# DMA semaphore wait targets in the tile loop rewritten in terms of the loop turn, which is passed to every engine's tile body

A Trainium2 kernel in raw Bass, reviewed for correctness before it was run.

## The reference

~~~python
import numpy as np
import jax
import jax.numpy as jnp
def _softmax(x, axis=-1):
    return jax.nn.softmax(x, axis=axis)
def _gelu(x):
    return jax.nn.gelu(x, approximate=True)
def _silu(x):
    return jax.nn.silu(x)
def _sigmoid(x):
    return jax.nn.sigmoid(x)
def _layernorm(x, axis=-1, eps=1e-05):
    m = jnp.mean(x, axis=axis, keepdims=True)
    v = jnp.var(x, axis=axis, keepdims=True)
    return (x - m) / jnp.sqrt(v + eps)
def _scatter_add(tgt, idx, src, axis=0):
    return tgt.at[idx].add(src)
def _segment_sum(src, seg, n):
    return jax.ops.segment_sum(src, seg, n)
kernel_name = 'mk_adaln_ffn_d1_seqx_r4_35b4e8'
def setup_inputs(seed: int=0):
    np.random.seed(seed)
    _w = jnp.asarray
    def _rec_inputs():
        import jax
        import jax.numpy as jnp
        _rk = jax.random.key(seed)
        x = -0.000125 + 0.9999 * jax.random.normal(jax.random.fold_in(_rk, 1), (128, 64, 1024), jnp.float32)
        _lenS = 64 - jax.random.randint(jax.random.fold_in(_rk, 7), (128,), 0, max(1, 64 // 4) + 1, jnp.int32)
        _lenS2 = 64 - jax.random.randint(jax.random.fold_in(_rk, 8), (128,), 0, max(1, 64 // 4) + 1, jnp.int32)
        cond_128 = 0.0061147 + 1.02565 * jax.random.normal(jax.random.fold_in(_rk, 11), (128, 128), jnp.float32)
        return (x, cond_128)
    x, cond_128 = _rec_inputs()
    def _L0_cond_setup():
        import jax, jax.numpy as jnp
        import numpy as np
        K = 8
        T = 1.0
        D_EMBD = 128
        IN_C = 64
        OUT_C = 64
        BS = 32
        H = 1024
        HID = 128
        key = jax.random.key(seed)
        ks = jax.random.split(key, 10)
        s = lambda fan_in: 1.0 / np.sqrt(fan_in)
        return {'x': jax.random.normal(ks[0], (BS, IN_C, H), dtype=jnp.float32), 'embedding': jax.random.normal(ks[1], (BS, D_EMBD), dtype=jnp.float32), 'W0': jax.random.normal(ks[2], (D_EMBD, HID), dtype=jnp.float32) * s(D_EMBD), 'b0': jnp.zeros((HID,), dtype=jnp.float32), 'W1': jax.random.normal(ks[3], (HID, HID), dtype=jnp.float32) * s(HID), 'b1': jnp.zeros((HID,), dtype=jnp.float32), 'W2': jax.random.normal(ks[4], (HID, K), dtype=jnp.float32) * s(HID), 'b2': jnp.zeros((K,), dtype=jnp.float32), 'weight': jax.random.normal(ks[5], (K, OUT_C, IN_C, 1), dtype=jnp.float32) * s(IN_C), 'bias_k': jax.random.normal(ks[6], (K, OUT_C), dtype=jnp.float32) * 0.1}
    _L0_cond_all = _L0_cond_setup()
    _L0_cond_in = {k: v for k, v in _L0_cond_all.items() if k in ('W0', 'b0', 'W1', 'b1', 'W2', 'b2', 'weight', 'bias_k')}
    del _L0_cond_all
    def _L0_ffn_setup():
        import jax, jax.numpy as jnp
        import numpy as np
        R = 16
        NUM_EXPERTS = 8
        TOP_K = 2
        LORA_ALPHA = 32
        SCALING = LORA_ALPHA / R
        key = jax.random.key(seed)
        ks = jax.random.split(key, 6)
        d_in, d_out = (1024, 1024)
        x = jax.random.normal(ks[0], (4, 512, d_in), dtype=jnp.float32)
        W_base = jax.random.normal(ks[1], (d_out, d_in), dtype=jnp.float32) * 0.02
        b_base = jax.random.normal(ks[2], (d_out,), dtype=jnp.float32) * 0.02
        W_router = jax.random.normal(ks[3], (NUM_EXPERTS, d_in), dtype=jnp.float32) * 0.01
        A = jax.random.normal(ks[4], (NUM_EXPERTS, R, d_in), dtype=jnp.float32) * 0.02
        B = jax.random.normal(ks[5], (NUM_EXPERTS, d_out, R), dtype=jnp.float32) * 0.02
        return {'x': x, 'W_base': W_base, 'b_base': b_base, 'W_router': W_router, 'A': A, 'B': B}
    _L0_ffn_all = _L0_ffn_setup()
    _L0_ffn_in = {k: v for k, v in _L0_ffn_all.items() if k in ('W_base', 'b_base', 'W_router', 'A', 'B')}
    del _L0_ffn_all
    return {'x': x, 'cond_128': cond_128, 'L0_cond_W0': _L0_cond_in['W0'], 'L0_cond_b0': _L0_cond_in['b0'], 'L0_cond_W1': _L0_cond_in['W1'], 'L0_cond_b1': _L0_cond_in['b1'], 'L0_cond_W2': _L0_cond_in['W2'], 'L0_cond_b2': _L0_cond_in['b2'], 'L0_cond_weight': _L0_cond_in['weight'], 'L0_cond_bias_k': _L0_cond_in['bias_k'], 'L0_ffn_W_base': _L0_ffn_in['W_base'], 'L0_ffn_b_base': _L0_ffn_in['b_base'], 'L0_ffn_W_router': _L0_ffn_in['W_router'], 'L0_ffn_A': _L0_ffn_in['A'], 'L0_ffn_B': _L0_ffn_in['B']}
def reference(x, cond_128, L0_cond_W0, L0_cond_b0, L0_cond_W1, L0_cond_b1, L0_cond_W2, L0_cond_b2, L0_cond_weight, L0_cond_bias_k, L0_ffn_W_base, L0_ffn_b_base, L0_ffn_W_router, L0_ffn_A, L0_ffn_B):
    import jax
    import jax.numpy as jnp
    def _L0_cond_ref(x, embedding, W0, b0, W1, b1, W2, b2, weight, bias_k):
        import jax, jax.numpy as jnp
        import numpy as np
        K = 8
        T = 1.0
        D_EMBD = 128
        IN_C = 64
        OUT_C = 64
        BS = 32
        H = 1024
        HID = 128
        h = jax.nn.gelu(embedding @ W0 + b0, approximate=False)
        h = jax.nn.gelu(h @ W1 + b1, approximate=False)
        att = jax.nn.softmax((h @ W2 + b2) / T, axis=-1)
        agg_w = jnp.einsum('bk,koi->boi', att, weight[..., 0])
        agg_b = att @ bias_k
        out = jnp.einsum('boi,bih->boh', agg_w, x) + agg_b[:, :, None]
        return out
    def _L0_ffn_ref(x, W_base, b_base, W_router, A, B):
        import jax, jax.numpy as jnp
        import numpy as np
        R = 16
        NUM_EXPERTS = 8
        TOP_K = 2
        LORA_ALPHA = 32
        SCALING = LORA_ALPHA / R
        orig_shape = x.shape
        d_in = x.shape[-1]
        x_flat = x.reshape(-1, d_in)
        logits = x_flat @ W_router.T
        probs = jax.nn.softmax(logits, axis=-1)
        topk_probs, topk_idx = jax.lax.top_k(probs, TOP_K)
        topk_probs = topk_probs / jnp.sum(topk_probs, axis=-1, keepdims=True)
        onehot = jax.nn.one_hot(topk_idx, NUM_EXPERTS, dtype=x.dtype)
        combine = jnp.einsum('nk,nke->ne', topk_probs, onehot)
        h = jnp.einsum('nd,erd->ner', x_flat, A)
        hw = h * combine[:, :, None]
        expert_out = jnp.einsum('ner,eor->no', hw, B) * SCALING
        base_out = x_flat @ W_base.T + b_base
        out = base_out + expert_out
        return out.reshape(*orig_shape[:-1], W_base.shape[0])
    x = x + _L0_ffn_ref(_L0_cond_ref(x, cond_128, L0_cond_W0, L0_cond_b0, L0_cond_W1, L0_cond_b1, L0_cond_W2, L0_cond_b2, L0_cond_weight, L0_cond_bias_k), L0_ffn_W_base, L0_ffn_b_base, L0_ffn_W_router, L0_ffn_A, L0_ffn_B)
    return x
_drawn_inputs = setup_inputs
def setup_inputs(seed=0):
    import zlib
    import numpy as np
    out = dict(_drawn_inputs(seed))
    spreads = {'L0_cond_b0': (0.0, 0.778), 'L0_cond_b1': (0.0, 0.466), 'L0_cond_b2': (0.0, 0.446)}
    factors = {'L0_ffn_b_base': 2.874}
    for name, (base, spread) in spreads.items():
        noise = np.random.default_rng([zlib.crc32(name.encode()), seed]).standard_normal(out[name].shape)
        drawn = base * np.exp(spread * noise) if base else spread * noise
        out[name] = jnp.asarray(drawn.astype(out[name].dtype))
    for name, factor in factors.items():
        out[name] = (out[name] * factor).astype(out[name].dtype)
    return out
~~~

## The kernel before

This version passed the check below.

~~~python
from contextlib import ExitStack
import numpy as np
import concourse.bass as bass
from concourse import mybir
ALU = mybir.AluOpType
ACT = mybir.ActivationFunctionType
F32 = mybir.dt.float32
F32R = mybir.dt.float32r
U32 = mybir.dt.uint32
AX_X = mybir.AxisListType.X
P = 128
BATCH, CH, D = 128, 64, 1024
HID = 128
KERNELS = 8
EXPERTS, RANK = 8, 16
ER = EXPERTS * RANK
PAIR = P // CH
TILES = BATCH // PAIR
DC = D // P
HALF = 512
AR = ER + EXPERTS
SLOTS = 4
STAGE = 4
O_BANK = HALF // TILES
LORA_SCALE = 2.0
C_IDENT, C_PAIR, C_PARITY, C_IOTA, C_DIAG, C_END = 0, 128, 192, 208, 224, 352
def shape_constants():
    c = np.zeros((P, C_END), np.float32)
    b = np.arange(P)
    c[b, C_IDENT + b] = 1.0
    c[b, C_PAIR + b // PAIR] = 1.0
    for par in range(PAIR):
        c[b % PAIR == par, C_PARITY + par * KERNELS:C_PARITY + (par + 1) * KERNELS] = 1.0
    c[:, C_IOTA:C_IOTA + EXPERTS] = np.arange(EXPERTS)
    c[:, C_IOTA + EXPERTS:C_DIAG] = np.arange(EXPERTS)
    for s in range(PAIR):
        c[s * CH:(s + 1) * CH, C_DIAG + s * CH:C_DIAG + (s + 1) * CH] = 1.0
    return c
def build(nc, x, condT, w0, b0, w1, b1, w2, b2, mix_w, mix_b, wT, b_base, arT, bT, consts, out):
    x_tiles = x.rearrange("(t p) h -> t p h", p=P)
    out_tiles = out.rearrange("(t p) h -> t p h", p=P)
    wT_chunks = wT.rearrange("(c p) n -> c p n", p=P)
    agg_b_dram = nc.dram_tensor("agg_b_rows", (BATCH, CH), F32, kind="Internal").ap()
    with ExitStack() as ctx:
        def sb(name, shape, dt=F32):
            return ctx.enter_context(nc.sbuf_tensor(name, shape, dt))
        def sem(name):
            return ctx.enter_context(nc.semaphore(name))
        w_hi = sb("w_hi", [P, DC, D], F32R)
        w_lo = sb("w_lo", [P, DC, D], F32R)
        ar_hi = sb("ar_hi", [P, DC, AR], F32R)
        ar_lo = sb("ar_lo", [P, DC, AR], F32R)
        b_hi = sb("b_hi", [P, D], F32R)
        b_lo = sb("b_lo", [P, D], F32R)
        agg_w = sb("agg_w", [P, TILES, CH])
        agg_b = sb("agg_b", [P, TILES * P])
        bias_out = sb("bias_out", [P, D])
        x_sb = sb("x_sb", [P, SLOTS, D])
        x_hi = sb("x_hi", [P, D], F32R)
        x_lo = sb("x_lo", [P, D], F32R)
        mix_hi = sb("mix_hi", [P, P], F32R)
        mix_lo = sb("mix_lo", [P, P], F32R)
        mix_pair = sb("mix_pair", [P, CH])
        mix_f32 = sb("mix_f32", [P, P])
        y_sb = sb("y_sb", [P, D])
        y_hi = sb("y_hi", [P, 2, D], F32R)
        y_lo = sb("y_lo", [P, 2, D], F32R)
        top_val = sb("top_val", [P, 8])
        logits_sb = sb("logits_sb", [P, EXPERTS])
        top_gap = sb("top_gap", [P, 1])
        top_idx = sb("top_idx", [P, 8], U32)
        picked = sb("picked", [P, 2, EXPERTS])
        ratio = sb("ratio", [P, 1])
        half_sum = sb("half_sum", [P, 1])
        first_w = sb("first_w", [P, 1])
        expert_w = sb("expert_w", [P, EXPERTS])
        hw = sb("hw", [P, ER])
        hwT_hi = sb("hwT_hi", [P, P], F32R)
        hwT_lo = sb("hwT_lo", [P, P], F32R)
        w_stage = sb("w_stage", [P, STAGE, DC * AR])
        mixw = agg_b[0:PAIR * KERNELS, :].rearrange("p (o n) -> p o n", o=CH)
        consts_sb = sb("consts_sb", [P, C_END])
        condT_sb = sb("condT_sb", [P, BATCH])
        w0_sb = sb("w0_sb", [P, HID])
        w1_sb = sb("w1_sb", [P, HID])
        w2_sb = sb("w2_sb", [P, KERNELS])
        b0_sb = sb("b0_sb", [P, 1])
        b1_sb = sb("b1_sb", [P, 1])
        b2_sb = sb("b2_sb", [P, KERNELS])
        mix_b_sb = sb("mix_b_sb", [KERNELS, CH])
        h1T = sb("h1T", [P, BATCH])
        h2T = sb("h2T", [P, BATCH])
        score = sb("score", [P, KERNELS])
        neg_max = sb("neg_max", [P, 1])
        score_exp = sb("score_exp", [P, KERNELS])
        exp_sum = sb("exp_sum", [P, 1])
        exp_inv = sb("exp_inv", [P, 1])
        att = sb("att", [P, KERNELS])
        att_par = sb("att_par", [P, PAIR * KERNELS])
        attT = sb("attT", [KERNELS, BATCH])
        attT_par = sb("attT_par", [PAIR * KERNELS, TILES])
        agg_b_rows = sb("agg_b_rows_sb", [P, CH])
        ident = consts_sb[:, C_IDENT:C_IDENT + P]
        pair_sel = consts_sb[:, C_PAIR:C_PAIR + TILES]
        parity = consts_sb[:, C_PARITY:C_PARITY + PAIR * KERNELS]
        diagonal = consts_sb[:, C_DIAG:C_END].rearrange("p (s o) -> p s o", s=PAIR)
        expert_no = consts_sb[:, C_IOTA:C_DIAG].rearrange("p (s e) -> p s e", s=2)
        ps_out = ctx.enter_context(nc.psum_tensor("ps_out", [P, 2, D], F32))
        ps_y = ctx.enter_context(nc.psum_tensor("ps_y", [P, D], F32))
        ps_ar = ctx.enter_context(nc.psum_tensor("ps_ar", [P, HALF], F32))
        ps_hwT = ctx.enter_context(nc.psum_tensor("ps_hwT", [P, HALF], F32))
        ps_agg = [ps_out[:, g // 2, g % 2 * HALF:(g % 2 + 1) * HALF] for g in range(4)]
        consts_in = sem("consts_in")
        cond_in = sem("cond_in")
        mixw_in = sem("mixw_in")
        w_in = [sem(f"w_in{s}") for s in range(STAGE)]
        bias_out_in = sem("bias_out_in")
        cond_mm = sem("cond_mm")
        gelu_done = sem("gelu_done")
        att_step = sem("att_step")
        score_exped = sem("score_exped")
        agg_mm = sem("agg_mm")
        agg_done = sem("agg_done")
        agg_b_out = sem("agg_b_out")
        agg_b_in = [sem("agg_b_in_first"), sem("agg_b_in_rest")]
        w_hi_done = sem("w_hi_done")
        w_lo_done = sem("w_lo_done")
        x_in = [sem(f"x_in{s}") for s in range(SLOTS)]
        stored = [sem(f"stored{s}") for s in range(SLOTS)]
        x_hi_done = sem("x_hi_done")
        x_lo_done = sem("x_lo_done")
        x_biased = sem("x_biased")
        mix_step = sem("mix_step")
        mix_done = sem("mix_done")
        y_mm = sem("y_mm")
        y_summed = sem("y_summed")
        y_hi_done = sem("y_hi_done")
        y_lo_done = sem("y_lo_done")
        ar_mm = sem("ar_mm")
        ratio_done = sem("ratio_done")
        routed = sem("routed")
        hw_done = sem("hw_done")
        hwT_mm = sem("hwT_mm")
        hwT_hi_done = sem("hwT_hi_done")
        hwT_lo_done = sem("hwT_lo_done")
        out_mm = sem("out_mm")
        out_done = sem("out_done")
        OUT_CREDIT = 2
        ROUTE_STEPS = 8
        MIX_STEPS = 3
        arT_cols = arT.rearrange("(c p) n -> p c n", p=P)
        weights = [(wT_chunks[c], w_hi[:, c, :], w_lo[:, c, :]) for c in range(DC)]
        weights += [(arT_cols, ar_hi[:].rearrange("p c n -> p (c n)"), ar_lo[:].rearrange("p c n -> p (c n)")),
                    (bT, b_hi[:], b_lo[:])]
        def staged(n):
            return w_stage[:, n % STAGE, 0:DC * AR if n == DC else D]
        def over_tiles(eng, tile):
            with eng.Fori(0, TILES // SLOTS - 1) as turn:
                for s in range(SLOTS):
                    tile(turn * SLOTS + s, s, SLOTS)
            for s in range(SLOTS):
                tile(TILES - SLOTS + s, s, SLOTS - 1 - s)
        def load_count(t, s):
            return (t - s) * (16 // SLOTS) + 16
        block = ctx.enter_context(nc.Block())
        @block.sync
        def _(sp):
            for s in range(2):
                sp.dma_start(x_sb[:, s, :], x_tiles[s]).then_inc(x_in[s], 16)
            for n, (src, _, _) in enumerate(weights):
                if n == STAGE:
                    for s in range(2, SLOTS):
                        sp.dma_start(x_sb[:, s, :], x_tiles[s]).then_inc(x_in[s], 16)
                if n >= STAGE:
                    sp.wait_ge(w_lo_done, n - STAGE + 1)
                dst = staged(n)
                if n == DC:
                    dst = dst.rearrange("p (c n) -> p c n", c=DC)
                sp.dma_start(dst, src).then_inc(w_in[n % STAGE], 16)
            def tile(t, s, ahead):
                sp.wait_ge(out_done, t + 1 + OUT_CREDIT)
                sp.dma_start(out_tiles[t], x_sb[:, s, :]).then_inc(stored[s], 16)
                if ahead >= SLOTS:
                    sp.wait_ge(stored[s], load_count(t, s))
                    sp.dma_start(x_sb[:, s, :], x_tiles[t + SLOTS]).then_inc(x_in[s], 16)
            over_tiles(sp, tile)
            for s in range(SLOTS):
                sp.wait_ge(stored[s], 16 * (TILES // SLOTS))
        @block.tensor
        def _(pe):
            def split_products(dst, terms, first, last):
                for n, (stat, mov) in enumerate(terms):
                    mm = nc.tensor.matmul(dst, stat, mov, start=first and n == 0,
                                          stop=last and n == len(terms) - 1)
                return mm
            def y_products():
                for c in range(DC):
                    cols = slice(c * P, (c + 1) * P)
                    mm = split_products(ps_y[:, cols], [
                        (x_hi[:, cols], mix_hi[:]), (x_hi[:, cols], mix_lo[:]),
                        (x_lo[:, cols], mix_hi[:])], True, True)
                mm.then_inc(y_mm, 1)
            pe.wait_ge(cond_in, 16 * 7)
            nc.tensor.matmul(ps_ar[:, 0:BATCH], w0_sb[:], condT_sb[:], start=True, stop=True).then_inc(cond_mm, 1)
            pe.wait_ge(gelu_done, 1)
            nc.tensor.matmul(ps_hwT[:, 0:BATCH], w1_sb[:], h1T[:], start=True, stop=True).then_inc(cond_mm, 1)
            pe.wait_ge(gelu_done, 2)
            nc.tensor.matmul(ps_ar[:, 0:KERNELS], h2T[:], w2_sb[:], start=True, stop=True).then_inc(cond_mm, 1)
            pe.wait_ge(consts_in, 32)
            pe.wait_ge(att_step, 5)
            nc.tensor.matmul(ps_hwT[0:PAIR * KERNELS, 0:TILES], att_par[:], pair_sel, start=True, stop=True).then_inc(cond_mm, 1)
            nc.tensor.matmul(ps_ar[0:KERNELS, 0:BATCH], att[:], ident, start=True, stop=True).then_inc(cond_mm, 1)
            pe.wait_ge(att_step, 6)
            pe.wait_ge(mixw_in, 16)
            for g in range(CH // O_BANK):
                if g >= 4:
                    pe.wait_ge(agg_done, g - 3)
                for j in range(O_BANK):
                    mm = nc.tensor.matmul(ps_agg[g % 4][:, j * TILES:(j + 1) * TILES],
                                          mixw[:, g * O_BANK + j, :], attT_par[:], start=True, stop=True)
                mm.then_inc(agg_mm, 1)
                if g == 0:
                    pe.wait_ge(att_step, 7)
                    nc.tensor.matmul(ps_hwT[:, P:P + CH], attT[:], mix_b_sb[:], start=True, stop=True).then_inc(cond_mm, 1)
            pe.wait_ge(x_hi_done, 1)
            pe.wait_ge(x_lo_done, 1)
            pe.wait_ge(mix_done, 1)
            y_products()
            pe.wait_ge(w_hi_done, len(weights))
            pe.wait_ge(w_lo_done, len(weights))
            def tile(t, s, ahead):
                u = s % 2
                if ahead >= 1:
                    pe.wait_ge(x_hi_done, t + 2)
                    pe.wait_ge(x_lo_done, t + 2)
                    pe.wait_ge(mix_done, t + 2)
                    pe.wait_ge(y_summed, t + 1)
                    y_products()
                pe.wait_ge(y_hi_done, t + 1)
                pe.wait_ge(y_lo_done, t + 1)
                pe.wait_ge(out_done, t + 1)
                for c in range(DC):
                    cols = slice(c * P, (c + 1) * P)
                    hi, lo = y_hi[:, u, cols], y_lo[:, u, cols]
                    split_products(ps_out[:, u, 0:HALF], [
                        (hi, w_hi[:, c, 0:HALF]), (hi, w_lo[:, c, 0:HALF])], c == 0, False)
                    split_products(ps_ar[:, 0:AR], [
                        (hi, ar_hi[:, c, :]), (hi, ar_lo[:, c, :])], c == 0, False)
                    split_products(ps_out[:, u, 0:HALF], [(lo, w_hi[:, c, 0:HALF])], False, False)
                    mm = split_products(ps_ar[:, 0:AR], [(lo, ar_hi[:, c, :])], False, c == DC - 1)
                mm.then_inc(ar_mm, 1)
                for c in range(DC):
                    cols = slice(c * P, (c + 1) * P)
                    hi, lo = y_hi[:, u, cols], y_lo[:, u, cols]
                    if c == DC - 2:
                        pe.wait_ge(hw_done, t + 1)
                        nc.tensor.transpose(ps_hwT[:, 0:P], hw[:], ident).then_inc(hwT_mm, 1)
                    split_products(ps_out[:, u, HALF:D], [
                        (hi, w_hi[:, c, HALF:D]), (hi, w_lo[:, c, HALF:D]),
                        (lo, w_hi[:, c, HALF:D])], c == 0, False)
                pe.wait_ge(hwT_hi_done, t + 1)
                for n in range(2):
                    half = slice(n * HALF, (n + 1) * HALF)
                    split_products(ps_out[:, u, half], [(hwT_hi[:], b_hi[:, half]), (hwT_hi[:], b_lo[:, half])],
                                   False, False)
                pe.wait_ge(hwT_lo_done, t + 1)
                for n in range(2):
                    half = slice(n * HALF, (n + 1) * HALF)
                    mm = split_products(ps_out[:, u, half], [(hwT_lo[:], b_hi[:, half])], False, True)
                mm.then_inc(out_mm, 1)
            over_tiles(pe, tile)
        @block.scalar
        def _(act):
            act.dma_start(condT_sb[:], condT).then_inc(cond_in, 16)
            act.dma_start(w0_sb[:], w0).then_inc(cond_in, 16)
            act.dma_start(b0_sb[:], b0).then_inc(cond_in, 16)
            act.dma_start(w1_sb[:], w1).then_inc(cond_in, 16)
            act.dma_start(b1_sb[:], b1).then_inc(cond_in, 16)
            act.dma_start(w2_sb[:], w2).then_inc(cond_in, 16)
            act.dma_start(mix_b_sb[:], mix_b).then_inc(cond_in, 16)
            act.dma_start(b2_sb[:], b2.partition_broadcast(P)).then_inc(consts_in, 16)
            act.dma_start(consts_sb[:], consts).then_inc(consts_in, 16)
            act.dma_start(mixw, mix_w).then_inc(mixw_in, 16)
            act.dma_start(bias_out[:], b_base.partition_broadcast(P)).then_inc(bias_out_in, 16)
            act.wait_ge(cond_mm, 1)
            nc.scalar.activation(h1T[:], ps_ar[:, 0:BATCH], ACT.Gelu, bias=b0_sb[:, 0:1]).then_inc(gelu_done, 1)
            act.wait_ge(cond_mm, 2)
            nc.scalar.activation(h2T[:], ps_hwT[:, 0:BATCH], ACT.Gelu, bias=b1_sb[:, 0:1]).then_inc(gelu_done, 1)
            act.wait_ge(att_step, 2)
            nc.scalar.activation(score_exp[:], score[:], ACT.Exp, bias=neg_max[:, 0:1],
                                 accum_out=exp_sum[:, 0:1]).then_inc(score_exped, 1)
            def split_weight(n):
                act.wait_ge(w_in[n % STAGE], 16 * (n // STAGE + 1))
                nc.scalar.copy(weights[n][1], staged(n)).then_inc(w_hi_done, 1)
            act.wait_ge(att_step, 8)
            act.dma_start(agg_b_dram, agg_b_rows[:]).then_inc(agg_b_out, 16)
            act.wait_ge(x_in[0], 16)
            nc.scalar.copy(x_hi[:], x_sb[:, 0, :]).then_inc(x_hi_done, 1)
            for n in range(2):
                split_weight(n)
            act.wait_ge(agg_b_out, 16)
            act.wait_ge(agg_mm, CH // O_BANK)
            agg_b_flat = agg_b_dram.rearrange("b c -> (b c)")
            first = SLOTS * P
            act.dma_start(agg_b[:, 0:first], agg_b_flat[0:first].partition_broadcast(P)).then_inc(agg_b_in[0], 16)
            act.dma_start(agg_b[:, first:], agg_b_flat[first:].partition_broadcast(P)).then_inc(agg_b_in[1], 16)
            for n in range(2, 6):
                split_weight(n)
            act.wait_ge(y_summed, 1)
            nc.scalar.copy(y_hi[:, 0, :], y_sb[:]).then_inc(y_hi_done, 1)
            act.wait_ge(x_in[1], 16)
            act.wait_ge(y_mm, 1)
            nc.scalar.copy(x_hi[:], x_sb[:, 1, :]).then_inc(x_hi_done, 1)
            for n in range(6, len(weights)):
                split_weight(n)
            def tile(t, s, ahead):
                if ahead >= 1:
                    act.wait_ge(y_summed, t + 2)
                    nc.scalar.copy(y_hi[:, (s + 1) % 2, :], y_sb[:]).then_inc(y_hi_done, 1)
                if ahead >= 2:
                    n = (s + 2) % SLOTS
                    act.wait_ge(x_in[n], load_count(t + 2, n))
                    act.wait_ge(y_mm, t + 2)
                    nc.scalar.copy(x_hi[:], x_sb[:, n, :]).then_inc(x_hi_done, 1)
                act.wait_ge(routed, ROUTE_STEPS * t + 3)
                nc.scalar.activation(ratio[:], top_gap[:], ACT.Exp).then_inc(ratio_done, 1)
                act.wait_ge(hwT_mm, t + 1)
                nc.scalar.copy(hwT_hi[:], ps_hwT[:, 0:P]).then_inc(hwT_hi_done, 1)
            over_tiles(act, tile)
        @block.gpsimd
        def _(pool):
            def split_weight(n):
                pool.wait_ge(w_hi_done, n + 1)
                nc.gpsimd.tensor_tensor(weights[n][2], staged(n), weights[n][1].bitcast(F32),
                                        ALU.subtract).then_inc(w_lo_done, 1)
            def mix_parts(t):
                nc.gpsimd.tensor_copy(mix_pair[:], agg_w[:, t, :]).then_inc(mix_step, 1)
                blocks = mix_pair[:].unsqueeze(1).to_broadcast([P, PAIR, CH])
                pool.wait_ge(mix_step, MIX_STEPS * t + 1)
                for part in (mix_f32, mix_hi):
                    nc.gpsimd.tensor_tensor(part[:].rearrange("p (s o) -> p s o", s=PAIR), blocks, diagonal,
                                            ALU.mult).then_inc(mix_step, 1)
                pool.wait_ge(mix_step, MIX_STEPS * t + 3)
                nc.gpsimd.tensor_tensor(mix_lo[:], mix_f32[:], mix_hi[:].bitcast(F32),
                                        ALU.subtract).then_inc(mix_done, 1)
            for n in range(2):
                split_weight(n)
            pool.wait_ge(consts_in, 32)
            pool.wait_ge(agg_done, CH // O_BANK)
            mix_parts(0)
            for n in range(2, 6):
                split_weight(n)
            pool.wait_ge(y_mm, 1)
            mix_parts(1)
            for n in range(6, len(weights)):
                split_weight(n)
            pool.wait_ge(bias_out_in, 16)
            pool.wait_ge(x_hi_done, 1)
            pool.wait_ge(x_lo_done, 1)
            nc.gpsimd.tensor_tensor(x_sb[:, 0, :], x_sb[:, 0, :], bias_out[:], ALU.add).then_inc(x_biased, 1)
            def tile(t, s, ahead):
                if ahead >= 2:
                    pool.wait_ge(y_mm, t + 2)
                    mix_parts(t + 2)
                if ahead >= 1:
                    n = (s + 1) % SLOTS
                    pool.wait_ge(x_hi_done, t + 2)
                    pool.wait_ge(x_lo_done, t + 2)
                    nc.gpsimd.tensor_tensor(x_sb[:, n, :], x_sb[:, n, :], bias_out[:],
                                            ALU.add).then_inc(x_biased, 1)
            over_tiles(pool, tile)
        @block.vector
        def _(dve):
            dve.wait_ge(cond_mm, 3)
            dve.wait_ge(consts_in, 32)
            nc.vector.tensor_tensor(score[:], ps_ar[:, 0:KERNELS], b2_sb[:], ALU.add).then_inc(att_step, 1)
            dve.wait_ge(att_step, 1)
            nc.vector.tensor_reduce(neg_max[:], score[:], AX_X, ALU.max, negate=True).then_inc(att_step, 1)
            dve.wait_ge(score_exped, 1)
            nc.vector.reciprocal(exp_inv[:], exp_sum[:]).then_inc(att_step, 1)
            dve.wait_ge(att_step, 3)
            nc.vector.tensor_scalar(att[:], score_exp[:], exp_inv[:, 0:1], None, ALU.mult).then_inc(att_step, 1)
            dve.wait_ge(att_step, 4)
            nc.vector.tensor_tensor(att_par[:].rearrange("p (s k) -> p s k", s=PAIR),
                                    att[:].unsqueeze(1).to_broadcast([P, PAIR, KERNELS]),
                                    parity.rearrange("p (s k) -> p s k", s=PAIR), ALU.mult).then_inc(att_step, 1)
            dve.wait_ge(cond_mm, 4)
            nc.vector.tensor_copy(attT_par[:], ps_hwT[0:PAIR * KERNELS, 0:TILES]).then_inc(att_step, 1)
            dve.wait_ge(cond_mm, 5)
            nc.vector.tensor_copy(attT[:], ps_ar[0:KERNELS, 0:BATCH]).then_inc(att_step, 1)
            dve.wait_ge(cond_mm, 6)
            nc.vector.tensor_copy(agg_b_rows[:], ps_hwT[:, P:P + CH]).then_inc(att_step, 1)
            def x_low(slot):
                nc.vector.tensor_tensor(x_lo[:], x_sb[:, slot, :], x_hi[:].bitcast(F32),
                                        ALU.subtract).then_inc(x_lo_done, 1)
            def y_sum(t):
                nc.vector.tensor_tensor(
                    y_sb[:].rearrange("p (c n) -> p c n", c=DC), ps_y[:].rearrange("p (c n) -> p c n", c=DC),
                    agg_b[:, bass.ts(t, P)].unsqueeze(1).to_broadcast([P, DC, P]), ALU.add).then_inc(y_summed, 1)
            def y_low(u):
                nc.vector.tensor_tensor(y_lo[:, u, :], y_sb[:], y_hi[:, u, :].bitcast(F32),
                                        ALU.subtract).then_inc(y_lo_done, 1)
            for g in range(CH // O_BANK):
                if g == 1:
                    dve.wait_ge(x_hi_done, 1)
                    x_low(0)
                dve.wait_ge(agg_mm, g + 1)
                nc.vector.tensor_copy(agg_w[:, :, g * O_BANK:(g + 1) * O_BANK].rearrange("p t o -> p o t"),
                                      ps_agg[g % 4].rearrange("p (o t) -> p o t", o=O_BANK)).then_inc(agg_done, 1)
            dve.wait_ge(y_mm, 1)
            dve.wait_ge(agg_b_in[0], 16)
            y_sum(0)
            dve.wait_ge(y_hi_done, 1)
            y_low(0)
            dve.wait_ge(x_hi_done, 2)
            x_low(1)
            dve.wait_ge(agg_b_in[1], 16)
            nc.vector.memset(half_sum[:], 0.0).then_inc(out_done, OUT_CREDIT)
            def tile(t, s, ahead):
                u = s % 2
                if ahead >= 1:
                    dve.wait_ge(y_mm, t + 2)
                    dve.wait_ge(y_lo_done, t + 1)
                    y_sum(t + 1)
                    dve.wait_ge(y_hi_done, t + 2)
                    y_low(1 - u)
                if ahead >= 2:
                    dve.wait_ge(x_hi_done, t + 3)
                    x_low((s + 2) % SLOTS)
                step = ROUTE_STEPS * t
                logits = ps_ar[:, ER:AR]
                dve.wait_ge(ar_mm, t + 1)
                nc.vector.tensor_copy(logits_sb[:], logits).then_inc(routed, 1)
                nc.vector.max(top_val[:], logits).then_inc(routed, 1)
                dve.wait_ge(routed, step + 2)
                nc.vector.tensor_tensor(top_gap[:], top_val[:, 1:2], top_val[:, 0:1],
                                        ALU.subtract).then_inc(routed, 1)
                nc.vector.max_index(top_idx[:], top_val[:], logits_sb[:]).then_inc(routed, 1)
                dve.wait_ge(routed, step + 4)
                nc.vector.tensor_tensor(picked[:], expert_no,
                                        top_idx[:, 0:2].unsqueeze(2).to_broadcast([P, 2, EXPERTS]),
                                        ALU.is_equal).then_inc(routed, 1)
                dve.wait_ge(ratio_done, t + 1)
                nc.vector.tensor_scalar(half_sum[:], ratio[:], 1.0 / LORA_SCALE, 1.0 / LORA_SCALE,
                                        ALU.mult, ALU.add).then_inc(routed, 1)
                dve.wait_ge(routed, step + 5)
                nc.vector.scalar_tensor_tensor(expert_w[:], picked[:, 1, :], ratio[:, 0:1], picked[:, 0, :],
                                               ALU.mult, ALU.add).then_inc(routed, 1)
                dve.wait_ge(routed, step + 6)
                nc.vector.reciprocal(first_w[:], half_sum[:]).then_inc(routed, 1)
                dve.wait_ge(routed, step + 8)
                nc.vector.scalar_tensor_tensor(
                    hw[:].rearrange("p (e r) -> p e r", e=EXPERTS),
                    ps_ar[:, 0:ER].rearrange("p (e r) -> p e r", e=EXPERTS), first_w[:, 0:1],
                    expert_w[:].unsqueeze(2).to_broadcast([P, EXPERTS, RANK]), ALU.mult, ALU.mult).then_inc(hw_done, 1)
                dve.wait_ge(hwT_hi_done, t + 1)
                nc.vector.tensor_tensor(hwT_lo[:], ps_hwT[:, 0:P], hwT_hi[:].bitcast(F32),
                                        ALU.subtract).then_inc(hwT_lo_done, 1)
                dve.wait_ge(out_mm, t + 1)
                dve.wait_ge(x_biased, t + 1)
                nc.vector.tensor_tensor(x_sb[:, s, :], ps_out[:, u, :], x_sb[:, s, :], ALU.add).then_inc(out_done, 1)
            over_tiles(dve, tile)
def kernel(x, cond_128, L0_cond_W0, L0_cond_b0, L0_cond_W1, L0_cond_b1, L0_cond_W2, L0_cond_b2,
           L0_cond_weight, L0_cond_bias_k, L0_ffn_W_base, L0_ffn_b_base, L0_ffn_W_router, L0_ffn_A, L0_ffn_B):
    import concourse.bacc as bacc
    from concourse.bass_utils import run_bass_kernel_spmd
    def lay(a):
        return np.ascontiguousarray(a)
    x = np.asarray(x)
    mix = np.asarray(L0_cond_weight)[..., 0]
    mix_w = np.zeros((PAIR, KERNELS, CH, PAIR, CH), mix.dtype)
    for par in range(PAIR):
        mix_w[par, :, :, par, :] = mix
    ar = np.concatenate([np.asarray(L0_ffn_A).reshape(ER, D), np.asarray(L0_ffn_W_router)], axis=0)
    arrays = {
        "x": lay(x.reshape(BATCH * CH, D)),
        "condT": lay(np.asarray(cond_128).T),
        "w0": lay(L0_cond_W0), "b0": lay(np.asarray(L0_cond_b0).reshape(HID, 1)),
        "w1": lay(L0_cond_W1), "b1": lay(np.asarray(L0_cond_b1).reshape(HID, 1)),
        "w2": lay(L0_cond_W2), "b2": lay(L0_cond_b2),
        "mix_w": lay(mix_w.reshape(PAIR * KERNELS, CH, P)), "mix_b": lay(L0_cond_bias_k),
        "wT": lay(np.asarray(L0_ffn_W_base).T), "b_base": lay(L0_ffn_b_base),
        "arT": lay(ar.T),
        "bT": lay(np.asarray(L0_ffn_B).transpose(0, 2, 1).reshape(ER, D)),
        "consts": shape_constants(),
    }
    nc = bacc.Bacc("TRN2", target_bir_lowering=False, num_devices=1)
    ins = [nc.dram_tensor("in_" + name, a.shape, mybir.dt.from_np(a.dtype), kind="ExternalInput").ap()
           for name, a in arrays.items()]
    out = nc.dram_tensor("result", (BATCH * CH, D), F32, kind="ExternalOutput").ap()
    build(nc, *ins, out)
    run = run_bass_kernel_spmd(nc, [{"in_" + name: a for name, a in arrays.items()}], core_ids=[0])
    return run.results[0]["result"].reshape(x.shape)
~~~

## The change

The tile bodies run in a loop of 15 turns over four slots, followed by an unrolled last turn. The change passes the turn number to each body, so the waits on the per-slot load and store semaphores can be written as `turn * 16 + 16`. This replaces a count recovered from the tile number by subtracting the slot and scaling. The scalar engine looks two tiles ahead, so it adds a turn when that tile falls in the next group of four.

~~~diff
--- before.py
+++ after.py
@@ -156,13 +156,13 @@
             return w_stage[:, n % STAGE, 0:DC * AR if n == DC else D]
         def over_tiles(eng, tile):
             with eng.Fori(0, TILES // SLOTS - 1) as turn:
                 for s in range(SLOTS):
-                    tile(turn * SLOTS + s, s, SLOTS)
+                    tile(turn * SLOTS + s, s, SLOTS, turn)
             for s in range(SLOTS):
-                tile(TILES - SLOTS + s, s, SLOTS - 1 - s)
-        def load_count(t, s):
-            return (t - s) * (16 // SLOTS) + 16
+                tile(TILES - SLOTS + s, s, SLOTS - 1 - s, TILES // SLOTS - 1)
+        def moved(turn):
+            return turn * 16 + 16
         block = ctx.enter_context(nc.Block())
         @block.sync
         def _(sp):
             for s in range(2):
@@ -176,13 +176,13 @@
                 dst = staged(n)
                 if n == DC:
                     dst = dst.rearrange("p (c n) -> p c n", c=DC)
                 sp.dma_start(dst, src).then_inc(w_in[n % STAGE], 16)
-            def tile(t, s, ahead):
+            def tile(t, s, ahead, turn):
                 sp.wait_ge(out_done, t + 1 + OUT_CREDIT)
                 sp.dma_start(out_tiles[t], x_sb[:, s, :]).then_inc(stored[s], 16)
                 if ahead >= SLOTS:
-                    sp.wait_ge(stored[s], load_count(t, s))
+                    sp.wait_ge(stored[s], moved(turn))
                     sp.dma_start(x_sb[:, s, :], x_tiles[t + SLOTS]).then_inc(x_in[s], 16)
             over_tiles(sp, tile)
             for s in range(SLOTS):
                 sp.wait_ge(stored[s], 16 * (TILES // SLOTS))
@@ -227,9 +227,9 @@
             pe.wait_ge(mix_done, 1)
             y_products()
             pe.wait_ge(w_hi_done, len(weights))
             pe.wait_ge(w_lo_done, len(weights))
-            def tile(t, s, ahead):
+            def tile(t, s, ahead, turn):
                 u = s % 2
                 if ahead >= 1:
                     pe.wait_ge(x_hi_done, t + 2)
                     pe.wait_ge(x_lo_done, t + 2)
@@ -312,15 +312,15 @@
             act.wait_ge(y_mm, 1)
             nc.scalar.copy(x_hi[:], x_sb[:, 1, :]).then_inc(x_hi_done, 1)
             for n in range(6, len(weights)):
                 split_weight(n)
-            def tile(t, s, ahead):
+            def tile(t, s, ahead, turn):
                 if ahead >= 1:
                     act.wait_ge(y_summed, t + 2)
                     nc.scalar.copy(y_hi[:, (s + 1) % 2, :], y_sb[:]).then_inc(y_hi_done, 1)
                 if ahead >= 2:
                     n = (s + 2) % SLOTS
-                    act.wait_ge(x_in[n], load_count(t + 2, n))
+                    act.wait_ge(x_in[n], moved(turn + (s + 2) // SLOTS))
                     act.wait_ge(y_mm, t + 2)
                     nc.scalar.copy(x_hi[:], x_sb[:, n, :]).then_inc(x_hi_done, 1)
                 act.wait_ge(routed, ROUTE_STEPS * t + 3)
                 nc.scalar.activation(ratio[:], top_gap[:], ACT.Exp).then_inc(ratio_done, 1)
@@ -357,9 +357,9 @@
             pool.wait_ge(bias_out_in, 16)
             pool.wait_ge(x_hi_done, 1)
             pool.wait_ge(x_lo_done, 1)
             nc.gpsimd.tensor_tensor(x_sb[:, 0, :], x_sb[:, 0, :], bias_out[:], ALU.add).then_inc(x_biased, 1)
-            def tile(t, s, ahead):
+            def tile(t, s, ahead, turn):
                 if ahead >= 2:
                     pool.wait_ge(y_mm, t + 2)
                     mix_parts(t + 2)
                 if ahead >= 1:
@@ -415,9 +415,9 @@
             dve.wait_ge(x_hi_done, 2)
             x_low(1)
             dve.wait_ge(agg_b_in[1], 16)
             nc.vector.memset(half_sum[:], 0.0).then_inc(out_done, OUT_CREDIT)
-            def tile(t, s, ahead):
+            def tile(t, s, ahead, turn):
                 u = s % 2
                 if ahead >= 1:
                     dve.wait_ge(y_mm, t + 2)
                     dve.wait_ge(y_lo_done, t + 1)
~~~

## The check

The check is the build for the chip, then a run in the instruction-level simulator with its race detector on. The run must end, and the outputs must be finite and agree with the reference within bounds. The ways it can end:

A. it passes
B. a data race: two accesses to the same memory (SBUF, PSUM or DRAM) that nothing orders, a PSUM bank conflict among them
C. a semaphore race: a wait that different increments can meet, or an increment or clear that is not ordered with a wait and can change what the wait sees
D. deadlock or hang: instructions wait on each other for ever, whether the build finds the cycle, the simulator stops, or the run times out
E. NaN or inf turns up in an output or on the way
F. wrong values: finite, but they differ from the reference by more than the check allows
G. a read of memory that was never written or still holds another tile's data, or an access out of bounds
H. the build refuses the kernel: no space, an operand or instruction that the hardware rules do not allow, or a check of the builder such as low-precision accumulation
I. the chip stops the program with an error

## The review, before the run

The change touches the targets of two semaphore families, `stored[s]` and `x_in[s]`, and the signature of five tile bodies. Buffers, instruction order, increments and all other waits are unchanged, so the main question is whether each new target equals the old one on every trip.

**Store wait on SP.** The old target was `(t - s) * (16 // SLOTS) + 16`. With t = 4·turn + s it equals 16·turn + 16, which is `moved(turn)`. Each turn adds one store of 16 to `stored[s]`, so the semaphore holds 16·(turn + 1) when this turn's store has landed. The reload of slot s therefore still follows the store that reads it. On the last turn `ahead` is at most 3, so SP neither waits nor reloads there. The final `16 * (TILES // SLOTS)` is 256, met by 15 + 1 stores per slot.

**Load wait on ACT.** This is the place that deserves the least trust, because the look-ahead of two crosses a group boundary. The new target is `moved(turn + (s + 2) // SLOTS)`.
- s = 0: n = 2, carry 0, target 16·turn + 16. Old: (4·turn + 2 − 2)·4 + 16, the same.
- s = 1: n = 3, carry 0, the same.
- s = 2: n = 0, carry 1, target 16·turn + 32. Old: (4·turn + 4 − 0)·4 + 16, the same.
- s = 3: n = 1, carry 1. Old: (4·turn + 5 − 1)·4 + 16, the same.

At turn 0, s = 2, the wait is for 32 on `x_in[0]`. That is the initial load plus the load of tile 4, which SP issues in tile 0. At turn 14, s = 3, the target is 256 on `x_in[1]`: one initial load and 15 reloads, so it is reachable.

In the unrolled turn, `TILES // SLOTS - 1` is 15. Bodies s = 0 and s = 1 have `ahead` 3 and 2 and wait for 256 on `x_in[2]` and `x_in[3]`, which those slots reach exactly. Bodies s = 2 and s = 3 skip the branch. No wait is too low or out of reach.

**Ambiguous increments.** The Trainium skill's DMA: Bandwidth & Descriptors page warns that two DMAs in flight on one semaphore can satisfy a wait together. Here each slot has its own pair, and a reload is issued only after that slot's store has completed. At most one transfer per semaphore is in flight, as before.

**Order of x_sb.** ACT's `x_in` wait protects its own copy. DVE's `x_low` follows through `x_hi_done`, and the Pool bias add waits for `x_hi_done` and `x_lo_done`. DVE's final add waits for `x_biased`, and SP's store waits for `out_done`. Apart from ACT's `x_in` wait, whose target is rewritten with the same value, none of these lines changed.

**Call sites.** `over_tiles` passes four arguments in both places, and the SP, PE, ACT, Pool and DVE bodies all take `(t, s, ahead, turn)`. Both uses of `load_count` are replaced. The early waits on `x_in[0]` and `x_in[1]` are literals.

**Register expressions.** `turn` belongs to the engine's own `Fori` and is used inside it; the tail passes a Python integer. Multiplying `turn` and adding constants was already done in `turn * SLOTS + s`. The carry `(s + 2) // SLOTS` is computed in Python on integers. The new expressions have fewer operations, so register pressure should not rise.

**Unchanged counts, rechecked.** `routed` gets 8 increments per tile, matching `ROUTE_STEPS`. `mix_step` gets 3, matching `MIX_STEPS`. `out_done` starts at 2, so PE's wait for t + 1 covers tile t − 2's use of the same half of `ps_out`. PSUM layout, numerics and initialisation are untouched from a version that passed.

Chances: A 96%, B 0.5%, C 0.5%, D 1%, E 0.2%, F 0.5%, G 0.3%, H 0.8%, I 0.2%.

Forecast: A.

## The result

The version passed the check.

## Why

The run shows that the changed version ends, draws no complaint from the race detector and agrees with the reference. The earlier version passed the same check. The explanation below comes from the code: the new wait targets are the old ones in another form.

**The load wait on ACT** is the riskiest line: `act.wait_ge(x_in[n], moved(turn + (s + 2) // SLOTS))`. With t = 4·turn + s, the old `load_count(t + 2, n)` gives 16·turn + 16 for s = 0 and 1, and 16·turn + 32 for s = 2 and 3. The carry `(s + 2) // SLOTS` is 0, 0, 1, 1, so the new target agrees in all four bodies.

Every target can be met. Each `x_in[s]` gets one initial load and one reload in each of the 15 looped turns, which makes 16 × 16 = 256. The largest target is 256: at turn 14 for s = 2 and 3, and in the unrolled turn for s = 0 and 1, where the turn argument is `TILES // SLOTS - 1`, that is 15. The other two unrolled bodies have `ahead` below 2 and skip the wait.

Two small slips show what holds the line up; neither was run.
- Without the carry, the body s = 2 at turn 0 would wait for 16 on `x_in[0]`. The initial load had already supplied that. The other wait in that branch, `act.wait_ge(y_mm, t + 2)`, concerns the reuse of `x_hi`, not the arrival of tile 4. The copy could then meet the reload of slot 0: a race, or stale values.
- Passing `TILES // SLOTS` to the unrolled bodies would ask for 272 on `x_in[2]`, which never exceeds 256. ACT would wait for ever.

**The store wait on SP** is `sp.wait_ge(stored[s], moved(turn))`. When the store of this turn is complete, `stored[s]` holds 16·(turn + 1), which is the target. The next line then reloads the slot. A target one turn lower would let SP issue the reload before this turn's store is complete (not run).

**One transfer in flight per semaphore.** A reload of slot s follows the wait on that slot's store. The store follows `out_done` for the tile, whose add waits on `x_biased`. The bias add waits on `x_hi_done`, and the `x_hi` copy waited on `x_in`. The previous load had therefore landed in full, and its increments cannot be mixed with those of the next. The earlier store in the same slot was awaited before the reload, so `stored[s]` is single-flight too.

**The signature.** `over_tiles` passes four arguments at both call sites, and all five bodies take `(t, s, ahead, turn)`. Both calls of `load_count` were replaced. A body left with three parameters would have failed while the kernel was being built (not run).

The evidence does not settle how the loop variable is lowered to registers, or whether the new form is cheaper. No register counts or timings are shown; only that the build accepted it.

## On a chip

A simulator pass does not show how the 16 increments of each load and store are spread over time on a chip. The skill's DMA page says that only the full 16 means the data has landed; by the code, every changed target is a multiple of 16 with one transfer in flight per semaphore, so the waits rely on no partial count. No chip run is shown.

## The review in hindsight

The forecast was right. The deciding step was to work out the old and new ACT targets for each s and find the carry: "s = 2: n = 0, carry 1, target 16·turn + 32", then to check the largest target, 256, against one initial load and 15 reloads.

One link was left short. The review says that a reload "is issued only after that slot's store has completed" and concludes at once that each semaphore has one transfer in flight. For `x_in[s]` that also needs the previous load to have landed before that store. It had, through the chain from the `x_in` wait by `x_hi_done`, `x_biased` and `out_done`, whose links the review lists in its next paragraph without joining them to this claim.

The remark that "register pressure should not rise" was reasoned from the expressions; the passing build shows only that they were accepted.

## What to carry to other kernels

When a wait target is rewritten from a tile number to a loop turn, compute the old and new targets for every slot. Take special care with bodies that look ahead past the end of a group, since these need a carry.
Then add up all increments over the whole run and compare them with the largest target, including the unrolled tail and the turn number it is given. For a DMA semaphore that is waited on transfer by transfer, also follow the chain that makes each transfer land before the next one on it is issued.
